# Router softmax exponentials of the experts block moved from GpSimd to ScalarE, with the launch code condensed

A Trainium2 kernel in raw Bass, reviewed for correctness before it was run.

## The reference

~~~python
import numpy as np
import jax
import jax.numpy as jnp
def _softmax(x, axis=-1):
    return jax.nn.softmax(x, axis=axis)
def _gelu(x):
    return jax.nn.gelu(x, approximate=True)
def _silu(x):
    return jax.nn.silu(x)
def _sigmoid(x):
    return jax.nn.sigmoid(x)
def _layernorm(x, axis=-1, eps=1e-05):
    m = jnp.mean(x, axis=axis, keepdims=True)
    v = jnp.var(x, axis=axis, keepdims=True)
    return (x - m) / jnp.sqrt(v + eps)
def _scatter_add(tgt, idx, src, axis=0):
    return tgt.at[idx].add(src)
def _segment_sum(src, seg, n):
    return jax.ops.segment_sum(src, seg, n)
kernel_name = 'mk_sandwich_d1_jaxref_r8_233588'
def setup_inputs(seed: int=0):
    np.random.seed(seed)
    _w = jnp.asarray
    def _L0_attn_setup():
        import jax, jax.numpy as jnp
        import numpy as np
        B, S, H = (2, 256, 128)
        NQ, NKV, HD, RANK = (16, 4, 64, 8)
        THETA = 10000.0
        LORA_SCALE = 16 / RANK
        ATTN_SCALE = 1.0 / np.sqrt(HD)
        def _lora_proj(x, W, A, Bm):
            return x @ W.T + x @ A.T @ Bm.T * LORA_SCALE
        def _rope(x, cos_h, sin_h):
            x1, x2 = (x[..., ::2], x[..., 1::2])
            return jnp.concatenate([x1 * cos_h - x2 * sin_h, x1 * sin_h + x2 * cos_h], axis=-1)
        def _forward(x, Wq, Wk, Wv, Wo, qA, qB, kA, kB, vA, vB, oA, oB):
            b, s, _ = x.shape
            q = _lora_proj(x, Wq, qA, qB).reshape(b, s, NQ, HD).transpose(0, 2, 1, 3)
            k = _lora_proj(x, Wk, kA, kB).reshape(b, s, NKV, HD).transpose(0, 2, 1, 3)
            v = _lora_proj(x, Wv, vA, vB).reshape(b, s, NKV, HD).transpose(0, 2, 1, 3)
            inv_freq = 1.0 / THETA ** (jnp.arange(0, HD, 2, dtype=jnp.float32) / HD)
            freqs = jnp.arange(s, dtype=jnp.float32)[:, None] * inv_freq[None, :]
            cos_h = jnp.cos(freqs)[None, None]
            sin_h = jnp.sin(freqs)[None, None]
            q = _rope(q, cos_h, sin_h)
            k = _rope(k, cos_h, sin_h)
            rep = NQ // NKV
            k = jnp.repeat(k, rep, axis=1)
            v = jnp.repeat(v, rep, axis=1)
            attn = jax.nn.softmax(jnp.einsum('bhqd,bhkd->bhqk', q, k) * ATTN_SCALE, axis=-1)
            out = jnp.einsum('bhqk,bhkd->bhqd', attn, v)
            out = out.transpose(0, 2, 1, 3).reshape(b, s, NQ * HD)
            return _lora_proj(out, Wo, oA, oB)
        key = jax.random.key(seed)
        ks = jax.random.split(key, 14)
        n = lambda k, shape, s: jax.random.normal(k, shape, jnp.float32) * s
        return {'x': n(ks[0], (B, S, H), 1.0), 'Wq': n(ks[1], (NQ * HD, H), 0.02), 'Wk': n(ks[2], (NKV * HD, H), 0.02), 'Wv': n(ks[3], (NKV * HD, H), 0.02), 'Wo': n(ks[4], (H, NQ * HD), 0.02), 'qA': n(ks[5], (RANK, H), 0.05), 'qB': n(ks[6], (NQ * HD, RANK), 0.05), 'kA': n(ks[7], (RANK, H), 0.05), 'kB': n(ks[8], (NKV * HD, RANK), 0.05), 'vA': n(ks[9], (RANK, H), 0.05), 'vB': n(ks[10], (NKV * HD, RANK), 0.05), 'oA': n(ks[11], (RANK, NQ * HD), 0.05), 'oB': n(ks[12], (H, RANK), 0.05)}
    _L0_attn_in = _L0_attn_setup()
    def _L0_ffn_setup():
        import jax, jax.numpy as jnp
        import numpy as np
        B, S, D = (4, 64, 128)
        E, K, H = (64, 8, 32)
        ES, HS = (2, 256)
        key = jax.random.key(seed)
        ks = jax.random.split(key, 8)
        scale = 0.02
        rn = lambda k, shape, s: jax.random.normal(k, shape, jnp.float32) * s
        return {'x': rn(ks[0], (B, S, D), 1.0), 'router_w': rn(ks[1], (D, E), scale), 'router_b': jnp.zeros((E,), jnp.float32), 'w1': rn(ks[2], (E, D, H), scale), 'b1': jnp.zeros((E, H), jnp.float32), 'w2': rn(ks[3], (E, H, D), scale), 'b2': jnp.zeros((E, D), jnp.float32), 'sw1': rn(ks[4], (ES, D, HS), scale), 'sb1': jnp.zeros((ES, HS), jnp.float32), 'sw2': rn(ks[5], (ES, HS, D), scale), 'sb2': jnp.zeros((ES, D), jnp.float32)}
    _L0_ffn_in = _L0_ffn_setup()
    _d = {'L0_attn_x': _L0_attn_in['x'], 'L0_attn_Wq': _L0_attn_in['Wq'], 'L0_attn_Wk': _L0_attn_in['Wk'], 'L0_attn_Wv': _L0_attn_in['Wv'], 'L0_attn_Wo': _L0_attn_in['Wo'], 'L0_attn_qA': _L0_attn_in['qA'], 'L0_attn_qB': _L0_attn_in['qB'], 'L0_attn_kA': _L0_attn_in['kA'], 'L0_attn_kB': _L0_attn_in['kB'], 'L0_attn_vA': _L0_attn_in['vA'], 'L0_attn_vB': _L0_attn_in['vB'], 'L0_attn_oA': _L0_attn_in['oA'], 'L0_attn_oB': _L0_attn_in['oB'], 'L0_ffn_router_w': _L0_ffn_in['router_w'], 'L0_ffn_router_b': _L0_ffn_in['router_b'], 'L0_ffn_w1': _L0_ffn_in['w1'], 'L0_ffn_b1': _L0_ffn_in['b1'], 'L0_ffn_w2': _L0_ffn_in['w2'], 'L0_ffn_b2': _L0_ffn_in['b2'], 'L0_ffn_sw1': _L0_ffn_in['sw1'], 'L0_ffn_sb1': _L0_ffn_in['sb1'], 'L0_ffn_sw2': _L0_ffn_in['sw2'], 'L0_ffn_sb2': _L0_ffn_in['sb2']}
    _x0 = _d['L0_attn_x']
    _d['L0_attn_x'] = jax.random.normal(jax.random.fold_in(jax.random.key(seed), 1), (16, 512, 128), dtype=_x0.dtype)
    del _x0
    return _d
def reference(L0_attn_x, L0_attn_Wq, L0_attn_Wk, L0_attn_Wv, L0_attn_Wo, L0_attn_qA, L0_attn_qB, L0_attn_kA, L0_attn_kB, L0_attn_vA, L0_attn_vB, L0_attn_oA, L0_attn_oB, L0_ffn_router_w, L0_ffn_router_b, L0_ffn_w1, L0_ffn_b1, L0_ffn_w2, L0_ffn_b2, L0_ffn_sw1, L0_ffn_sb1, L0_ffn_sw2, L0_ffn_sb2):
    def _L0_attn_ref(x, Wq, Wk, Wv, Wo, qA, qB, kA, kB, vA, vB, oA, oB):
        import jax, jax.numpy as jnp
        import numpy as np
        B, S, H = (2, 256, 128)
        NQ, NKV, HD, RANK = (16, 4, 64, 8)
        THETA = 10000.0
        LORA_SCALE = 16 / RANK
        ATTN_SCALE = 1.0 / np.sqrt(HD)
        def _lora_proj(x, W, A, Bm):
            return x @ W.T + x @ A.T @ Bm.T * LORA_SCALE
        def _rope(x, cos_h, sin_h):
            x1, x2 = (x[..., ::2], x[..., 1::2])
            return jnp.concatenate([x1 * cos_h - x2 * sin_h, x1 * sin_h + x2 * cos_h], axis=-1)
        def _forward(x, Wq, Wk, Wv, Wo, qA, qB, kA, kB, vA, vB, oA, oB):
            b, s, _ = x.shape
            q = _lora_proj(x, Wq, qA, qB).reshape(b, s, NQ, HD).transpose(0, 2, 1, 3)
            k = _lora_proj(x, Wk, kA, kB).reshape(b, s, NKV, HD).transpose(0, 2, 1, 3)
            v = _lora_proj(x, Wv, vA, vB).reshape(b, s, NKV, HD).transpose(0, 2, 1, 3)
            inv_freq = 1.0 / THETA ** (jnp.arange(0, HD, 2, dtype=jnp.float32) / HD)
            freqs = jnp.arange(s, dtype=jnp.float32)[:, None] * inv_freq[None, :]
            cos_h = jnp.cos(freqs)[None, None]
            sin_h = jnp.sin(freqs)[None, None]
            q = _rope(q, cos_h, sin_h)
            k = _rope(k, cos_h, sin_h)
            rep = NQ // NKV
            k = jnp.repeat(k, rep, axis=1)
            v = jnp.repeat(v, rep, axis=1)
            attn = jax.nn.softmax(jnp.einsum('bhqd,bhkd->bhqk', q, k) * ATTN_SCALE, axis=-1)
            out = jnp.einsum('bhqk,bhkd->bhqd', attn, v)
            out = out.transpose(0, 2, 1, 3).reshape(b, s, NQ * HD)
            return _lora_proj(out, Wo, oA, oB)
        return _forward(x, Wq, Wk, Wv, Wo, qA, qB, kA, kB, vA, vB, oA, oB)
    def _L0_ffn_ref(x, router_w, router_b, w1, b1, w2, b2, sw1, sb1, sw2, sb2):
        import jax, jax.numpy as jnp
        import numpy as np
        B, S, D = (4, 64, 128)
        E, K, H = (64, 8, 32)
        ES, HS = (2, 256)
        b_, s_, d_ = x.shape
        xf = x.reshape(-1, d_)
        probs = jax.nn.softmax(xf @ router_w + router_b, axis=-1)
        tw, ti = jax.lax.top_k(probs, K)
        tw = tw / jnp.sum(tw, axis=-1, keepdims=True)
        def body(acc, p):
            W1, B1, W2, B2, e = p
            h = jax.nn.silu(xf @ W1 + B1) @ W2 + B2
            cw = jnp.sum(jnp.where(ti == e, tw, 0.0), axis=-1)
            return (acc + cw[:, None] * h, None)
        routed, _ = jax.lax.scan(body, jnp.zeros_like(xf), (w1, b1, w2, b2, jnp.arange(w1.shape[0])))
        def shared_mlp(W1, B1, W2, B2):
            return jax.nn.silu(xf @ W1 + B1) @ W2 + B2
        shared = jnp.sum(jax.vmap(shared_mlp)(sw1, sb1, sw2, sb2), axis=0)
        return (routed + shared).reshape(b_, s_, d_)
    x = L0_attn_x
    x = x + _layernorm(_L0_attn_ref(_layernorm(x, axis=-1), L0_attn_Wq, L0_attn_Wk, L0_attn_Wv, L0_attn_Wo, L0_attn_qA, L0_attn_qB, L0_attn_kA, L0_attn_kB, L0_attn_vA, L0_attn_vB, L0_attn_oA, L0_attn_oB), axis=-1)
    x = x + _layernorm(_L0_ffn_ref(_layernorm(x, axis=-1), L0_ffn_router_w, L0_ffn_router_b, L0_ffn_w1, L0_ffn_b1, L0_ffn_w2, L0_ffn_b2, L0_ffn_sw1, L0_ffn_sb1, L0_ffn_sw2, L0_ffn_sb2), axis=-1)
    return x
_drawn_inputs = setup_inputs
def setup_inputs(seed=0):
    import zlib
    import numpy as np
    out = dict(_drawn_inputs(seed))
    spreads = {'L0_ffn_router_b': (0.0, 0.1),
     'L0_ffn_b1': (0.0, 0.8),
     'L0_ffn_b2': (0.0, 0.1),
     'L0_ffn_sb1': (0.0, 0.1),
     'L0_ffn_sb2': (0.0, 0.1)}
    factors = {'L0_ffn_w1': 3.416, 'L0_ffn_w2': 3.12}
    for name, (base, spread) in spreads.items():
        noise = np.random.default_rng([zlib.crc32(name.encode()), seed]).standard_normal(out[name].shape)
        drawn = base * np.exp(spread * noise) if base else spread * noise
        out[name] = jnp.asarray(drawn.astype(out[name].dtype))
    for name, factor in factors.items():
        out[name] = (out[name] * factor).astype(out[name].dtype)
    return out
~~~

## The kernel before

This version passed the check below.

Parts that the change does not touch are left out, as marked.

~~~python
import math
from contextlib import ExitStack
import concourse.bass as bass
from concourse import mybir
F32 = mybir.dt.float32
F32R = mybir.dt.float32r
ALU = mybir.AluOpType
ACT = mybir.ActivationFunctionType
AX_X = mybir.AxisListType.X
P = 128
NQ, NKV, HD, RANK = 16, 4, 64, 8
HALF = HD // 2
NE, EH, TOPK = 64, 32, 8
ES, HS = 2, 256
EPS = 1e-5
LORA_SCALE = 16 / RANK
QK_SCALE = HD ** -0.5
class Batch:
    def __init__(self, const, reg=None):
        self.const, self.reg = const, reg
        self.parity = const % 2
    def plus(self, n):
        return Batch(self.const + n, self.reg)
    def index(self):
        return self.const if self.reg is None else self.reg * 2 + self.const
    def nth(self, per_batch, k):
        base = self.const * per_batch + k
        return base if self.reg is None else self.reg * (2 * per_batch) + base
    def has(self, per_batch, k):
        return self.const * per_batch + k > 0
def attention_block(nc, ctx, args, x1_dram):
    x, Wq, Wk, Wv, Wo, qA, qB, kA, kB, vA, vB, oA, oB, cos_t, sin_t, ident_d, sel_d = args
    NB, S, D = x.shape
    TT = S // P
    UNITS = NQ * TT
    GROUPS = UNITS // 4
    PAIRS = NQ // 2
    QKV = (NQ + 2 * NKV) * HD
    OCH = QKV // P
    PROJ = TT * (QKV // 512)
    assert D == P and S == 512 and NB % 2 == 0 and NB >= 4
    def sb(name, shape, dt=F32):
        return ctx.enter_context(nc.sbuf_tensor(name, shape, dt))
    def psum(name):
        return ctx.enter_context(nc.psum_tensor(name, [P, 512], F32))
    def sem(name):
        return ctx.enter_context(nc.semaphore(name))
    q_stack = [sb(f"q_stack{i}", [P, NQ, S], F32R) for i in range(2)]
    k_stack = [sb(f"k_stack{i}", [P, NKV, 2, S], F32R) for i in range(2)]
    v_sb = [sb(f"v_sb{i}", [P, TT, NKV * HD]) for i in range(2)]
    probs = sb("probs", [P, 4, S])
    probs_t = [sb(f"probs_t{i}", [P, 2, 4, 2 * P]) for i in range(2)]
    o_t = sb("o_t", [P, PAIRS, S])
    wqkv_hi = sb("wqkv_hi", [P, QKV], F32R)
# ... lines 55 to 134 left out
    def unit(u):
        g = u // 4
        pair, half = g // 2, g % 2
        qt = 2 * half + u % 4 // 2
        return pair * 2 + u % 2, qt
    def bank_of(u):
        return 1 if u == UNITS - 1 else u % 3
    def before_in_bank(u):
        return {0: -4, 1: -1, 2: -2, UNITS - 1: UNITS - 3}.get(u, u - 3)
    jobs = [("proj", 0), ("proj", 1)]
    for n in range(PROJ):
        if n + 2 < PROJ:
            jobs.append(("proj", n + 2))
        jobs += [("turn", n, 0), ("turn", n, 1)]
    job_at = {}
    for j, job in enumerate(jobs):
        job_at.setdefault(6 + j * 3 // 2, []).append((j, job))
    JOBS = len(jobs)
    job_of = {job: j for j, job in enumerate(jobs)}
    assert max(job_at) < UNITS - 4
    PREP_PE = 1 + JOBS
    step_of = {job: u for u, here in job_at.items() for _, job in here}
    split_at = {}
    for n in range(PROJ):
        split_at.setdefault(max(step_of["proj", n] + 2, step_of["turn", n - 2, 1] + 1 if n >= 2 else 0), []).append(n)
    POST_INV, POST_SCALE = 2, 3
    POST_PROJ = POST_SCALE + PAIRS
    POST_Y = POST_PROJ + PAIRS
    PER_POST_PE = 1 + PAIRS + 1
    def lora_of(o):
        return 0 if o < 8 else 1 if o < 10 else 2
    x_tiles = x.rearrange("b (t p) d -> p (b t) d", p=P)
    x1_tiles = x1_dram.rearrange("b (t p) d -> p (b t) d", p=P)
    block = ctx.enter_context(nc.Block())
    def slots(eng, slot):
        slot(Batch(0), first=True, left=NB - 1)
        slot(Batch(1), left=NB - 2)
        if NB > 4:
            with eng.Fori(0, NB // 2 - 2) as i:
                slot(Batch(2, i), left=2)
                slot(Batch(3, i), left=2)
# ... lines 176 to 178 left out
    def _(sp):
# ... lines 180 to 215 left out
        sp.wait_ge(x1_stored, 16 * NB)
    @block.gpsimd
    def _(pool):
        nc.gpsimd.memset(minus_half[:], -0.5)
        nc.gpsimd.memset(eps[:], EPS).then_inc(ready_pool, 1)
        pool.wait_ge(ready_pool, 1)
        def rstd_of(which, b, stat, done, chain_value):
            pool.wait_ge(stat, b.nth(1, 1))
            nc.gpsimd.tensor_tensor(rstd[:, which, :], mean_var[:, which, :, 1], eps[:], ALU.add).then_inc(pool_chain, 1)
            pool.wait_ge(pool_chain, chain_value)
            nc.gpsimd.tensor_tensor(rstd[:, which, :], rstd[:, which, :], minus_half[:], ALU.pow).then_inc(done, 1)
        def rotate_and_split(c, n):
            col, r = n % 3, n % 2
# ... lines 229 to 231 left out
            s4 = rs[:, 0:heads * HD].rearrange("p (h e i) -> p h e i", e=2, i=HALF)
            pool.wait_ge(roped, c.nth(PROJ, n + 1))
            nc.gpsimd.tensor_tensor(c4[:, :, 0, :], c4[:, :, 0, :], s4[:, :, 1, :], ALU.subtract)
            nc.gpsimd.tensor_tensor(c4[:, :, 1, :], c4[:, :, 1, :], s4[:, :, 0, :], ALU.add).then_inc(rope_sum, 1)
            pool.wait_ge(split_hi, c.nth(PROJ, n + 1))
            if col < 2:
                o3 = out[:].rearrange("p (h w) -> p h w", h=heads)
                nc.gpsimd.tensor_tensor(o3[:, :, HD:2 * HD], rc[:].rearrange("p (h w) -> p h w", h=heads),
                                        o3[:, :, 0:HD], ALU.subtract).then_inc(split_lo, 1)
            else:
                o4 = out[:].rearrange("p (h c w) -> p h c w", h=heads, c=4)
                src = rc[:, 0:heads * HD].rearrange("p (h w) -> p h w", h=heads).unsqueeze(2).to_broadcast([P, heads, 2, HD])
                nc.gpsimd.tensor_tensor(o4[:, :, 2:4, :], src, o4[:, :, 0:2, :], ALU.subtract).then_inc(split_lo, 1)
        def slot(b, left=0, first=False):
            if left:
                rstd_of(0, b.plus(1), prep_stat, prep_rstd, 2 if first else b.nth(2, 1))
            for n in range(PROJ):
                if left:
                    rotate_and_split(b.plus(1), n)
                if n == 4 and not first:
                    rstd_of(1, b.plus(-1), post_stat, post_rstd, b.nth(2, 2 if left else 1))
        rstd_of(0, Batch(0), prep_stat, prep_rstd, 1)
        for n in range(PROJ):
            rotate_and_split(Batch(0), n)
        slots(pool, slot)
        rstd_of(1, Batch(NB - 1), post_stat, post_rstd, 2 * NB)
    @block.scalar
    def _(act):
        act.wait_ge(set_pe, 1)
        nc.scalar.activation(lora_b[:, 0:4, :], ps_scores[0][0:RANK, :], ACT.Copy, scale=LORA_SCALE)
        nc.scalar.activation(lora_b[:, 4:8, :], ps_scores[1][0:RANK, :], ACT.Copy, scale=LORA_SCALE)
        nc.scalar.activation(lora_b[:, 8:12, :], ps_scores[2][0:RANK, :], ACT.Copy, scale=LORA_SCALE)
        nc.scalar.activation(lora_b[:, 12, :], ps_turned[0][0:RANK, 0:P], ACT.Copy, scale=LORA_SCALE).then_inc(set_act, 1)
        act.wait_ge(set_pe, 2)
        for n in range(3):
            for c0, c1, is_v in ((0, 512, False),) if n < 2 else ((0, 256, False), (256, 512, True)):
# ... lines 268 to 272 left out
        ins.then_inc(set_act, 1)
        act.wait_ge(set_pe, 3)
        nc.scalar.activation(wo_t[:, 0:4, :], ps_turned[1][:].rearrange("p (c d) -> p c d", c=4), ACT.Copy)
        nc.scalar.activation(wo_t[:, 4:8, :], ps_out[:].rearrange("p (c d) -> p c d", c=4), ACT.Copy).then_inc(set_act, 1)
        def x_hi(c):
            act.wait_ge(prep_pe, c.nth(PREP_PE, 1))
            nc.scalar.activation(xt_hi[:], ps_prep[:], ACT.Copy).then_inc(xt_hi_done, 1)
        def split_high(c, n):
            col, r = n % 3, n % 2
            act.wait_ge(rope_sum, c.nth(PROJ, n + 1))
            before = job_of["turn", (n - 2) % PROJ, 1] + 2 - (PREP_PE if n < 2 else 0)
            if c.has(PREP_PE, before):
                act.wait_ge(prep_pe, c.nth(PREP_PE, before))
            if col < 2:
                o3 = qk_split[r][:].rearrange("p (h w) -> p h w", h=8)
# ... lines 288 to 293 left out
        def exp(b, u):
            head, qt = unit(u)
            act.wait_ge(maxed, b.nth(UNITS, u + 1))
            if b.has(UNITS, u - 3):
                act.wait_ge(turned, b.nth(UNITS, u - 3))
            nc.scalar.activation(probs[:, u % 4, :], ps_scores[bank_of(u)][:], ACT.Exp,
                                 bias=neg_max[:, u % 4:u % 4 + 1],
                                 accum_out=sums[b.parity][:, qt, head:head + 1]).then_inc(exped, 1)
        def copy_turned(b, u):
            g = u // 4
            act.wait_ge(turned, b.nth(UNITS, u + 1))
            if u % 4 == 0 and b.has(GROUPS, g - 1):
                act.wait_ge(attended, b.nth(GROUPS, g - 1))
            qo = u % 4 // 2 * P
            nc.scalar.activation(probs_t[g % 2][:, u % 2, :, qo:qo + P],
                                 ps_turned[u % 2][:].rearrange("p (k q) -> p k q", k=4), ACT.Copy).then_inc(turned_out, 1)
        def copy_out(b, pair):
            act.wait_ge(attended, b.nth(GROUPS, 2 * pair + 2))
            if b.has(PAIRS, pair + 1 - PAIRS):
                act.wait_ge(projected, b.nth(PAIRS, pair + 1 - PAIRS))
            nc.scalar.activation(o_t[:, pair, :], ps_out[:], ACT.Copy).then_inc(o_copied, 1)
        def inverse_hi(a):
            act.wait_ge(post_pe, a.nth(PER_POST_PE, 1))
            nc.scalar.activation(inv_hi[:], ps_post[0:NQ, :], ACT.Copy).then_inc(inv_hi_done, 1)
        def copy_y(a):
            act.wait_ge(projected, a.nth(PAIRS, PAIRS))
            nc.scalar.activation(y_t[:], ps_post[:], ACT.Copy).then_inc(y_copied, 1)
        def slot(b, left=0, first=False):
            for u in range(UNITS):
                if u >= 12 and (u - 12) % 8 == 0:
                    copy_out(b, (u - 12) // 8)
                if u + 2 < UNITS:
# ... lines 326 to 328 left out
                copy_turned(b, u)
                if not first and u == POST_INV:
                    inverse_hi(b.plus(-1))
                if not first and u == POST_Y:
                    copy_y(b.plus(-1))
                if left and u == 4:
                    x_hi(b.plus(1))
                if left:
# ... lines 337 to 343 left out
        exp(Batch(0), 1)
        slots(act, slot)
        inverse_hi(Batch(NB - 1))
        copy_y(Batch(NB - 1))
    @block.vector
    def _(dve):
# ... lines 350 to 363 left out
        def normalise(which, out, src, t):
            return nc.vector.tensor_scalar(out[:, t, :], src[:, t, :], mean_var[:, which, t, 0:1], rstd[:, which, t:t + 1],
                                           ALU.subtract, ALU.mult)
        def norm_x(c):
# ... lines 368 to 440 left out
        def slot(b, left=0, first=False):
            for u in range(UNITS):
                if u + 3 < UNITS:
                    maxima(b, u + 3)
                elif left:
                    maxima(b.plus(1), u + 3 - UNITS)
                if left and u == 0:
                    norm_x(b.plus(1))
                if left and u == 2:
                    norm_x_out(b.plus(1))
                if left and u == 4:
                    x_lo(b.plus(1))
                if left:
# ... lines 454 to 484 left out
    def _(pe):
# ... lines 486 to 551 left out
        def attend(b, g, k):
            pair, half = g // 2, g % 2
            if k == 0:
                pe.wait_ge(turned_out, b.nth(UNITS, 4 * g + 4))
                if half == 0 and b.has(PAIRS, pair):
                    pe.wait_ge(o_copied, b.nth(PAIRS, pair))
            for j in range(2):
# ... lines 559 to 587 left out
        def slot(b, left=0, first=False):
            for u in range(UNITS):
# ... lines 590 to 594 left out
                if u >= 4:
                    attend(b, u // 4 - 1, u % 4)
                if left and u == 3:
                    turn_x(b.plus(1))
                if left:
# ... lines 600 to 613 left out
        c = Batch(0)
        turn_x(c)
        for j, job in enumerate(jobs):
            do_job(c, j, job)
        for u in range(3):
            scores(c, u)
        slots(pe, slot)
        a = Batch(NB - 1)
        inverse_rows(a)
        for pair in range(PAIRS):
            spread_inverse(a, pair)
        for pair in range(PAIRS):
            project(a, pair)
        turn_y(a)
def experts_block(nc, ctx, args, x1_dram, out):
    router_w, router_b, w1, b1, w2, b2, sw1, sb1, sw2, sb2, ident_d = args
    NB, S, D = x1_dram.shape
    TT = S // P
    EC = NE * EH // P
    EPC = P // EH
    SC = ES * HS // P
    CHUNKS = EC + SC
    assert D == P and CHUNKS % 4 == 0
    def sb(name, shape, dt=F32):
        return ctx.enter_context(nc.sbuf_tensor(name, shape, dt))
    def psum(name):
        return ctx.enter_context(nc.psum_tensor(name, [P, 512], F32))
    def sem(name):
        return ctx.enter_context(nc.semaphore(name))
    w1_sb = sb("w1_sb", [P, CHUNKS * P])
    w1_hi = sb("w1_hi", [P, CHUNKS * P], F32R)
    w1_lo = sb("w1_lo", [P, CHUNKS * P], F32R)
    w2_sb = sb("w2_sb", [P, CHUNKS, D])
    bias_rows = sb("bias_rows", [CHUNKS + ES, P])
    bias_cols = sb("bias_cols", [P, CHUNKS + ES])
    sb2_sum = sb("sb2_sum", [P, 1])
    b2_sb = sb("b2_sb", [P, D])
    b2_hi = sb("b2_hi", [P, D], F32R)
    b2_lo = sb("b2_lo", [P, D], F32R)
    router_sb = sb("router_sb", [P, NE])
    router_bias = sb("router_bias", [P, NE])
    spread_raw = sb("spread_raw", [P, EC * P])
    spread = sb("spread", [P, EC * P], F32R)
    ident2 = sb("ident2", [P, P])
    xe_in = sb("xe_in", [P, TT, D])
    xe_norm = sb("xe_norm", [P, TT, D])
    xe_t = sb("xe_t", [P, S])
    xe_hi = [sb(f"xe_hi{i}", [P, S], F32R) for i in range(2)]
    xe_lo = [sb(f"xe_lo{i}", [P, S], F32R) for i in range(2)]
    weight_t = [sb(f"weight_t{i}", [P, S], F32R) for i in range(2)]
    hidden = sb("hidden", [P, 4, S])
    gated = sb("gated", [P, 4, S])
    logits = sb("logits", [P, TT, NE])
    euler = sb("euler", [P, TT, NE])
    expo = sb("expo", [P, TT, NE])
    chosen = sb("chosen", [P, TT, NE])
    weights = sb("weights", [P, TT, NE])
    weight_split = sb("weight_split", [P, TT, 2, NE])
    top8 = sb("top8", [P, TT, TOPK])
    small = sb("small", [P, 5, TT])
    ye_t = sb("ye_t", [P, S])
    xe_again = sb("xe_again", [P, TT, D])
    out_sb = sb("out_sb", [P, TT, D])
    stats = sb("stats2", [P, 2, TT, 6])
    mean_var = sb("mean_var2", [P, 2, TT, 2])
    rstd = sb("rstd2", [P, 2, TT])
    minus_half = sb("minus_half2", [P, TT])
    eps = sb("eps2", [P, TT])
    ps_hidden = [psum(f"ps_hidden{i}") for i in range(2)]
    ps_weight = [psum(f"ps_weight{i}") for i in range(2)]
    ps_y = [psum(f"ps_y{i}") for i in range(2)]
    ps_prep = psum("ps_prep2")
    ps_post = psum("ps_post2")
    loaded_small = sem("loaded_small")
    loaded_w1 = sem("loaded_w1")
    loaded_w2 = sem("loaded_w2")
    set_pool = sem("set_pool")
    set_pe2 = sem("set_pe2")
    set_act2 = sem("set_act2")
    set_dve2 = sem("set_dve2")
    xe_loaded = sem("xe_loaded")
    norm_dve = sem("norm_dve")
    norm_stat = sem("norm_stat")
    norm_rstd = sem("norm_rstd")
    pool_chain2 = sem("pool_chain2")
    prep_pe2 = sem("prep_pe2")
    xe_copied = sem("xe_copied")
    split_dve = sem("split_dve")
    route_dve = sem("route_dve")
    route_exp = sem("route_exp")
    weight_ready = sem("weight_ready")
    up_done = sem("up_done")
    activated = sem("activated")
    weighted = sem("weighted")
    down_done = sem("down_done")
    ye_copied = sem("ye_copied")
    post_pe2 = sem("post_pe2")
    post_stat2 = sem("post_stat2")
    post_rstd2 = sem("post_rstd2")
    post_dve2 = sem("post_dve2")
    xe_again_loaded = sem("xe_again_loaded")
    out_done = sem("out_done")
    out_stored = sem("out_stored")
    N_STATS, N_OUT, N_TURN, N_SPLIT, R_LOGITS, R_SHIFT = 0, 1, 2, 3, 4, 5
    R_PROBS, R_TOP, R_MATCH, R_PICK, R_WEIGH, R_LO, R_TURN, R_COPY = 8, 9, 10, 11, 12, 13, 14, 15
    Y_TURN, Y_STATS, Y_OUT = 1, 2, 5
    PREP_PE = 3
    ROUTE = 11
    x1_tiles = x1_dram.rearrange("b (t p) d -> p (b t) d", p=P)
    out_tiles = out.rearrange("b (t p) d -> p (b t) d", p=P)
    block = ctx.enter_context(nc.Block())
    def slots(eng, slot):
        slot(Batch(0), first=True, left=NB - 1)
        slot(Batch(1), left=NB - 2)
        if NB > 4:
            with eng.Fori(0, NB // 2 - 2) as i:
                slot(Batch(2, i), left=2)
                slot(Batch(3, i), left=2)
        slot(Batch(NB - 2), left=1)
        slot(Batch(NB - 1), left=0)
    @block.sync
    def _(sp):
        sp.dma_start(xe_in[:], x1_tiles[:, 0:TT, :]).then_inc(xe_loaded, 16)
        sp.dma_start(ident2[:], ident_d).then_inc(loaded_small, 16)
        sp.dma_start(router_sb[:], router_w).then_inc(loaded_small, 16)
        sp.dma_start(router_bias[:], router_b.partition_broadcast(P)).then_inc(loaded_small, 16)
        sp.dma_start(bias_rows[0:EC, :], b1.rearrange("(c e) h -> c (e h)", e=EPC)).then_inc(loaded_small, 16)
        sp.dma_start(bias_rows[EC:CHUNKS, :], sb1.rearrange("e (c h) -> (e c) h", h=P)).then_inc(loaded_small, 16)
        sp.dma_start(bias_rows[CHUNKS:CHUNKS + ES, :], sb2).then_inc(loaded_small, 16)
        sp.dma_start(b2_sb[0:NE, :], b2).then_inc(loaded_small, 16)
        sp.dma_start(b2_sb[NE:2 * NE, :], b2).then_inc(loaded_small, 16)
        sp.dma_start(w1_sb[:, 0:EC * P].rearrange("d (e h) -> d e h", e=NE), w1.rearrange("e d h -> d e h")).then_inc(loaded_w1, 16)
        sp.dma_start(w1_sb[:, EC * P:CHUNKS * P].rearrange("d (e h) -> d e h", e=ES), sw1.rearrange("e d h -> d e h")).then_inc(loaded_w1, 16)
        sp.dma_start(w2_sb[:, 0:EC, :], w2.rearrange("(c e) h d -> (e h) c d", e=EPC)).then_inc(loaded_w2, 16)
        sp.dma_start(w2_sb[:, EC:CHUNKS, :], sw2.rearrange("e (c h) d -> h (e c) d", h=P)).then_inc(loaded_w2, 16)
        def load_x1(c):
            sp.wait_ge(norm_dve, c.nth(1, 0))
            sp.dma_start(xe_in[:], x1_tiles[:, bass.ds(c.index() * TT, TT), :]).then_inc(xe_loaded, 16)
        def load_again(a):
            if a.has(1, 0):
                sp.wait_ge(out_done, a.nth(1, 0))
            sp.dma_start(xe_again[:], x1_tiles[:, bass.ds(a.index() * TT, TT), :]).then_inc(xe_again_loaded, 16)
        def store(a):
            sp.wait_ge(out_done, a.nth(1, 1))
            sp.dma_start(out_tiles[:, bass.ds(a.index() * TT, TT), :], out_sb[:]).then_inc(out_stored, 16)
        def slot(b, left=0, first=False):
            if left >= 2:
                load_x1(b.plus(2))
            if not first:
                load_again(b.plus(-1))
                store(b.plus(-1))
        load_x1(Batch(1))
        slots(sp, slot)
        load_again(Batch(NB - 1))
        store(Batch(NB - 1))
        sp.wait_ge(out_stored, 16 * NB)
    @block.gpsimd
    def _(pool):
        nc.gpsimd.memset(minus_half[:], -0.5)
        nc.gpsimd.memset(eps[:], EPS)
        nc.gpsimd.memset(euler[:], math.e)
        nc.gpsimd.memset(spread_raw[:], 0.0).then_inc(set_pool, 1)
        pool.wait_ge(set_pool, 1)
        view = spread_raw[:].rearrange("p (c e h) -> p c e h", c=EC, e=EPC)
        for half in range(2):
            nc.gpsimd.affine_select(out=view, in_=view, compare_op=ALU.not_equal, fill=1.0, base=-half * NE,
                                    pattern=[[-EPC, EC], [-1, EPC], [0, EH]], channel_multiplier=1).then_inc(set_pool, 1)
            pool.wait_ge(set_pool, 2 + half)
        def rstd_of(which, b, stat, done, chain_value):
            pool.wait_ge(stat, b.nth(1, 1))
            nc.gpsimd.tensor_tensor(rstd[:, which, :], mean_var[:, which, :, 1], eps[:], ALU.add).then_inc(pool_chain2, 1)
            pool.wait_ge(pool_chain2, chain_value)
            nc.gpsimd.tensor_tensor(rstd[:, which, :], rstd[:, which, :], minus_half[:], ALU.pow).then_inc(done, 1)
        def exponentials(c):
            pool.wait_ge(route_dve, c.nth(ROUTE, 3))
            nc.gpsimd.tensor_tensor(expo[:], euler[:], logits[:], ALU.pow).then_inc(route_exp, 1)
        def slot(b, left=0, first=False):
            if left:
                rstd_of(0, b.plus(1), norm_stat, norm_rstd, 2 if first else b.nth(2, 1))
            if not first:
                rstd_of(1, b.plus(-1), post_stat2, post_rstd2, b.nth(2, 2 if left else 1))
            if left:
                exponentials(b.plus(1))
        rstd_of(0, Batch(0), norm_stat, norm_rstd, 1)
        exponentials(Batch(0))
        slots(pool, slot)
        rstd_of(1, Batch(NB - 1), post_stat2, post_rstd2, 2 * NB)
    @block.scalar
    def _(act):
        act.wait_ge(set_pe2, 1)
        nc.scalar.activation(bias_cols[:], ps_post[:, 0:CHUNKS + ES], ACT.Copy).then_inc(set_act2, 1)
        act.wait_ge(set_act2, 1)
        act.wait_ge(set_dve2, 1)
        def copy_x(c):
            act.wait_ge(prep_pe2, c.nth(PREP_PE, 1))
            if c.has(2, 0):
                act.wait_ge(split_dve, c.nth(2, 0))
            nc.scalar.activation(xe_t[:], ps_prep[:], ACT.Copy).then_inc(xe_copied, 1)
        def activate(b, c):
            act.wait_ge(up_done, b.nth(CHUNKS, c + 1))
            if c < EC:
                if b.has(EC, max(c - 3, 0)):
                    act.wait_ge(weighted, b.nth(EC, max(c - 3, 0)))
                dst = hidden
            else:
                act.wait_ge(down_done, b.nth(CHUNKS, c - 3))
                dst = gated
            nc.scalar.activation(dst[:, c % 4, :], ps_hidden[c % 2][:], ACT.Silu, bias=bias_cols[:, c:c + 1]).then_inc(activated, 1)
        def copy_y(b):
            act.wait_ge(down_done, b.nth(CHUNKS, CHUNKS))
            if b.has(1, 0):
                act.wait_ge(post_pe2, b.nth(1, 0))
            nc.scalar.activation(ye_t[:], ps_y[b.parity][:], ACT.Identity, bias=sb2_sum[:, 0:1]).then_inc(ye_copied, 1)
        def slot(b, left=0, first=False):
            for c in range(CHUNKS):
                if not first and c == 0:
                    copy_y(b.plus(-1))
                if c + 2 < CHUNKS:
                    activate(b, c + 2)
                elif left:
                    activate(b.plus(1), c + 2 - CHUNKS)
                if left and c == N_TURN:
                    copy_x(b.plus(1))
        copy_x(Batch(0))
        activate(Batch(0), 0)
        activate(Batch(0), 1)
        slots(act, slot)
        copy_y(Batch(NB - 1))
    @block.vector
    def _(dve):
        def variance(which, src, stat):
            for t in range(TT):
                nc.vector.bn_stats(stats[:, which, t, :], src[:, t, :])
            dve.drain()
            for t in range(TT):
                last = nc.vector.bn_aggr(mean_var[:, which, t, :], stats[:, which, t, :])
            last.then_inc(stat, 1)
        def normalise(which, out, src, t):
            return nc.vector.tensor_scalar(out[:, t, :], src[:, t, :], mean_var[:, which, t, 0:1], rstd[:, which, t:t + 1],
                                           ALU.subtract, ALU.mult)
        def norm_x(c):
            dve.wait_ge(xe_loaded, c.nth(16, 16))
            variance(0, xe_in, norm_stat)
        def norm_out(c):
            dve.wait_ge(norm_rstd, c.nth(1, 1))
            if c.has(PREP_PE, 1 - PREP_PE):
                dve.wait_ge(prep_pe2, c.nth(PREP_PE, 1 - PREP_PE))
            for t in range(TT):
                last = normalise(0, xe_norm, xe_in, t)
            last.then_inc(norm_dve, 1)
        def split_x(c):
            dve.wait_ge(xe_copied, c.nth(1, 1))
            if c.has(CHUNKS, -CHUNKS):
                dve.wait_ge(up_done, c.nth(CHUNKS, -CHUNKS))
            nc.vector.tensor_copy(xe_hi[c.parity][:], xe_t[:]).then_inc(split_dve, 1)
            dve.wait_ge(split_dve, c.nth(2, 1))
            nc.vector.tensor_tensor(xe_lo[c.parity][:], xe_t[:], xe_hi[c.parity][:].bitcast(F32), ALU.subtract).then_inc(split_dve, 1)
        def per_token(k):
            return small[:, k, :].unsqueeze(2).to_broadcast([P, TT, NE])
        def shift_logits(c):
            dve.wait_ge(prep_pe2, c.nth(PREP_PE, 2))
            bias = router_bias[:].unsqueeze(1).to_broadcast([P, TT, NE])
            nc.vector.tensor_tensor(logits[:], ps_prep[:, 0:TT * NE].rearrange("p (t e) -> p t e", t=TT), bias, ALU.add).then_inc(route_dve, 1)
            dve.wait_ge(route_dve, c.nth(ROUTE, 1))
            nc.vector.reduce_max(small[:, 0, :], logits[:], AX_X, negate=True).then_inc(route_dve, 1)
            dve.wait_ge(route_dve, c.nth(ROUTE, 2))
            nc.vector.tensor_tensor(logits[:], logits[:], per_token(0), ALU.add).then_inc(route_dve, 1)
        def probabilities(c):
            dve.wait_ge(route_exp, c.nth(1, 1))
            nc.vector.reduce_sum(small[:, 1, :], expo[:], AX_X).then_inc(route_dve, 1)
            dve.wait_ge(route_dve, c.nth(ROUTE, 4))
            nc.vector.reciprocal(small[:, 2, :], small[:, 1, :]).then_inc(route_dve, 1)
            dve.wait_ge(route_dve, c.nth(ROUTE, 5))
            nc.vector.tensor_tensor(expo[:], expo[:], per_token(2), ALU.mult).then_inc(route_dve, 1)
        def top(c):
            dve.drain()
            for t in range(TT):
                last = nc.vector.max(top8[:, t, :], expo[:, t, :])
            last.then_inc(route_dve, 1)
        def match(c):
            dve.wait_ge(route_dve, c.nth(ROUTE, 7))
            nc.vector.reduce_sum(small[:, 3, :], top8[:], AX_X)
            for t in range(TT):
                last = nc.vector.match_replace(chosen[:, t, :], top8[:, t, :], expo[:, t, :], -1.0)
            last.then_inc(route_dve, 1)
        def pick(c):
            dve.wait_ge(route_dve, c.nth(ROUTE, 8))
            nc.vector.scalar_tensor_tensor(weights[:], chosen[:], 0.0, expo[:], ALU.is_lt, ALU.mult)
            nc.vector.reciprocal(small[:, 4, :], small[:, 3, :]).then_inc(route_dve, 1)
        def weigh(c):
            dve.wait_ge(route_dve, c.nth(ROUTE, 9))
            nc.vector.tensor_tensor(weights[:], weights[:], per_token(4), ALU.mult).then_inc(route_dve, 1)
            dve.wait_ge(route_dve, c.nth(ROUTE, 10))
            if c.has(PREP_PE, 0):
                dve.wait_ge(prep_pe2, c.nth(PREP_PE, 0))
# ... lines 909 to 912 left out
        def copy_weights(c):
            dve.wait_ge(prep_pe2, c.nth(PREP_PE, 3))
            if c.has(CHUNKS, -CHUNKS):
                dve.wait_ge(down_done, c.nth(CHUNKS, -CHUNKS))
            nc.vector.tensor_copy(weight_t[c.parity][:], ps_prep[:]).then_inc(route_dve, 1)
        def weigh_hidden(b, c):
            dve.wait_ge(activated, b.nth(CHUNKS, c + 1))
# ... lines 920 to 936 left out
        ROUTER = {N_STATS: norm_x, N_OUT: norm_out, N_SPLIT: split_x, R_SHIFT: shift_logits, R_PROBS: probabilities,
                  R_TOP: top, R_MATCH: match, R_PICK: pick, R_WEIGH: weigh, R_LO: weigh_lo, R_COPY: copy_weights}
        def slot(b, left=0, first=False):
            for c in range(CHUNKS):
# ... lines 941 to 943 left out
                elif left:
                    weigh_hidden(b.plus(1), c + 2 - CHUNKS)
                if left and c in ROUTER:
                    ROUTER[c](b.plus(1))
                if not first and c == Y_STATS:
                    y_stats(b.plus(-1))
                if not first and c == Y_OUT:
                    y_out(b.plus(-1))
        c = Batch(0)
# ... lines 953 to 981 left out
    def _(pe):
        mm, turn = nc.tensor.matmul, nc.tensor.transpose
        def turn_x(c):
            pe.wait_ge(norm_dve, c.nth(1, 1))
            if c.has(ROUTE, 0):
                pe.wait_ge(route_dve, c.nth(ROUTE, 0))
            for t in range(TT):
                last = turn(ps_prep[:, t * P:(t + 1) * P], xe_norm[:, t, :], ident2[:])
            last.then_inc(prep_pe2, 1)
        def make_logits(c):
            pe.wait_ge(xe_copied, c.nth(1, 1))
            for t in range(TT):
                last = mm(ps_prep[:, t * NE:(t + 1) * NE], xe_t[:, t * P:(t + 1) * P], router_sb[:], start=True, stop=True)
            last.then_inc(prep_pe2, 1)
        def turn_weights(c):
# ... lines 997 to 1000 left out
        def up(b, c):
            if c == 0:
                pe.wait_ge(split_dve, b.nth(2, 2))
                pe.wait_ge(route_dve, b.nth(ROUTE, ROUTE))
            if b.has(CHUNKS, c - 1):
                pe.wait_ge(activated, b.nth(CHUNKS, c - 1))
# ... lines 1007 to 1028 left out
        def turn_y(a):
            pe.wait_ge(ye_copied, a.nth(1, 1))
            if a.has(1, 0):
                pe.wait_ge(post_dve2, a.nth(1, 0))
            for t in range(TT):
                last = turn(ps_post[:, t * P:(t + 1) * P], ye_t[:, t * P:(t + 1) * P], ident2[:])
            last.then_inc(post_pe2, 1)
        def slot(b, left=0, first=False):
            for c in range(CHUNKS):
                down(b, c)
                if c + 2 < CHUNKS:
                    up(b, c + 2)
                elif left:
                    up(b.plus(1), c + 2 - CHUNKS)
                if left and c == N_TURN:
                    turn_x(b.plus(1))
                if left and c == R_LOGITS:
                    make_logits(b.plus(1))
                if left and c == R_TURN:
                    turn_weights(b.plus(1))
                if not first and c == Y_TURN:
                    turn_y(b.plus(-1))
        pe.wait_ge(loaded_small, 8 * 16)
        turn(ps_post[:, 0:CHUNKS + ES], bias_rows[:], ident2[0:CHUNKS + ES, 0:CHUNKS + ES]).then_inc(set_pe2, 1)
        c = Batch(0)
        turn_x(c)
        make_logits(c)
        turn_weights(c)
        pe.wait_ge(set_dve2, 6)
        pe.wait_ge(loaded_w2, 32)
        up(c, 0)
        up(c, 1)
        slots(pe, slot)
        turn_y(Batch(NB - 1))
def layer_kernel(nc, x, Wq, Wk, Wv, Wo, qA, qB, kA, kB, vA, vB, oA, oB, router_w, router_b,
                 w1, b1, w2, b2, sw1, sb1, sw2, sb2, cos_t, sin_t, ident_d, sel_d, out):
    x1_dram = nc.dram_tensor("x_after_attention", x.shape, F32, kind="Internal").ap()
    with ExitStack() as ctx:
        attention_block(nc, ctx, (x, Wq, Wk, Wv, Wo, qA, qB, kA, kB, vA, vB, oA, oB, cos_t, sin_t, ident_d, sel_d), x1_dram)
    with ExitStack() as ctx:
        experts_block(nc, ctx, (router_w, router_b, w1, b1, w2, b2, sw1, sb1, sw2, sb2, ident_d), x1_dram, out)
_INS = ['L0_attn_x', 'L0_attn_Wq', 'L0_attn_Wk', 'L0_attn_Wv', 'L0_attn_Wo', 'L0_attn_qA', 'L0_attn_qB', 'L0_attn_kA',
        'L0_attn_kB', 'L0_attn_vA', 'L0_attn_vB', 'L0_attn_oA', 'L0_attn_oB', 'L0_ffn_router_w', 'L0_ffn_router_b',
        'L0_ffn_w1', 'L0_ffn_b1', 'L0_ffn_w2', 'L0_ffn_b2', 'L0_ffn_sw1', 'L0_ffn_sb1', 'L0_ffn_sw2', 'L0_ffn_sb2']
def _constants(seq):
    import numpy as np
    inv_freq = (1.0 / np.float32(10000.0) ** (np.arange(0, HD, 2, dtype=np.float32) / np.float32(HD))).astype(np.float32)
    freqs = np.arange(seq, dtype=np.float32)[:, None] * inv_freq[None, :]
    def tiled(a):
        return np.ascontiguousarray(a.astype(np.float32).reshape(seq // P, P, HALF).transpose(1, 0, 2))
    pair_head = np.arange(NQ * HD) // HD
    sel = (np.arange(NQ)[:, None] == pair_head[None, :]).astype(np.float32)
    return {'cos': tiled(np.cos(freqs)), 'sin': tiled(np.sin(freqs)), 'ident': np.eye(P, dtype=np.float32), 'sel': sel}
def _build(arrays_in):
    import numpy as _np
    import concourse.bacc as _bacc
    from concourse import mybir as _mybir
    nc = _bacc.Bacc("TRN2", target_bir_lowering=False, num_devices=1)
    arrays, args = {}, []
    for name in _INS:
        a = _np.ascontiguousarray(arrays_in[name])
        arrays[f"in_{name}_dram"] = a
    for name, a in _constants(arrays_in['L0_attn_x'].shape[1]).items():
        arrays[f"const_{name}_dram"] = a
    for name, a in arrays.items():
        args.append(nc.dram_tensor(name, a.shape, _mybir.dt.from_np(a.dtype), kind="ExternalInput").ap())
    shape = arrays_in['L0_attn_x'].shape
    args.append(nc.dram_tensor("out_0_dram", shape, _mybir.dt.float32, kind="ExternalOutput").ap())
    layer_kernel(nc, *args)
    return nc, arrays
def kernel(**inputs):
    from concourse.bass_utils import run_bass_kernel_spmd as _run
    nc, arrays = _build(inputs)
    r = _run(nc, [arrays], core_ids=[0])
    return r.results[0]["out_0_dram"]
~~~

## The change

The router's exponentials were computed on GpSimd as a power with base e, which needed a constant tile filled with e. The change computes them on ScalarE with its own Exp function, in a new step R_EXP at chunk 6, and drops the constant tile and its memset. Per batch, GpSimd in the experts block keeps only the two rstd chains. The build helper is folded into `kernel` with the same tensors in the same order.

~~~diff
--- before.py
+++ after.py
@@ -1,5 +1,4 @@
-import math
 from contextlib import ExitStack
 import concourse.bass as bass
 from concourse import mybir
 F32 = mybir.dt.float32
@@ -663,9 +662,8 @@
     weight_t = [sb(f"weight_t{i}", [P, S], F32R) for i in range(2)]
     hidden = sb("hidden", [P, 4, S])
     gated = sb("gated", [P, 4, S])
     logits = sb("logits", [P, TT, NE])
-    euler = sb("euler", [P, TT, NE])
     expo = sb("expo", [P, TT, NE])
     chosen = sb("chosen", [P, TT, NE])
     weights = sb("weights", [P, TT, NE])
     weight_split = sb("weight_split", [P, TT, 2, NE])
@@ -713,9 +711,9 @@
     post_dve2 = sem("post_dve2")
     xe_again_loaded = sem("xe_again_loaded")
     out_done = sem("out_done")
     out_stored = sem("out_stored")
-    N_STATS, N_OUT, N_TURN, N_SPLIT, R_LOGITS, R_SHIFT = 0, 1, 2, 3, 4, 5
+    N_STATS, N_OUT, N_TURN, N_SPLIT, R_LOGITS, R_SHIFT, R_EXP = 0, 1, 2, 3, 4, 5, 6
     R_PROBS, R_TOP, R_MATCH, R_PICK, R_WEIGH, R_LO, R_TURN, R_COPY = 8, 9, 10, 11, 12, 13, 14, 15
     Y_TURN, Y_STATS, Y_OUT = 1, 2, 5
     PREP_PE = 3
     ROUTE = 11
@@ -770,9 +768,8 @@
     @block.gpsimd
     def _(pool):
         nc.gpsimd.memset(minus_half[:], -0.5)
         nc.gpsimd.memset(eps[:], EPS)
-        nc.gpsimd.memset(euler[:], math.e)
         nc.gpsimd.memset(spread_raw[:], 0.0).then_inc(set_pool, 1)
         pool.wait_ge(set_pool, 1)
         view = spread_raw[:].rearrange("p (c e h) -> p c e h", c=EC, e=EPC)
         for half in range(2):
@@ -783,20 +780,14 @@
             pool.wait_ge(stat, b.nth(1, 1))
             nc.gpsimd.tensor_tensor(rstd[:, which, :], mean_var[:, which, :, 1], eps[:], ALU.add).then_inc(pool_chain2, 1)
             pool.wait_ge(pool_chain2, chain_value)
             nc.gpsimd.tensor_tensor(rstd[:, which, :], rstd[:, which, :], minus_half[:], ALU.pow).then_inc(done, 1)
-        def exponentials(c):
-            pool.wait_ge(route_dve, c.nth(ROUTE, 3))
-            nc.gpsimd.tensor_tensor(expo[:], euler[:], logits[:], ALU.pow).then_inc(route_exp, 1)
         def slot(b, left=0, first=False):
             if left:
                 rstd_of(0, b.plus(1), norm_stat, norm_rstd, 2 if first else b.nth(2, 1))
             if not first:
                 rstd_of(1, b.plus(-1), post_stat2, post_rstd2, b.nth(2, 2 if left else 1))
-            if left:
-                exponentials(b.plus(1))
         rstd_of(0, Batch(0), norm_stat, norm_rstd, 1)
-        exponentials(Batch(0))
         slots(pool, slot)
         rstd_of(1, Batch(NB - 1), post_stat2, post_rstd2, 2 * NB)
     @block.scalar
     def _(act):
@@ -818,8 +809,11 @@
             else:
                 act.wait_ge(down_done, b.nth(CHUNKS, c - 3))
                 dst = gated
             nc.scalar.activation(dst[:, c % 4, :], ps_hidden[c % 2][:], ACT.Silu, bias=bias_cols[:, c:c + 1]).then_inc(activated, 1)
+        def exponentials(c):
+            act.wait_ge(route_dve, c.nth(ROUTE, 3))
+            nc.scalar.activation(expo[:], logits[:], ACT.Exp).then_inc(route_exp, 1)
         def copy_y(b):
             act.wait_ge(down_done, b.nth(CHUNKS, CHUNKS))
             if b.has(1, 0):
                 act.wait_ge(post_pe2, b.nth(1, 0))
@@ -833,9 +827,12 @@
                 elif left:
                     activate(b.plus(1), c + 2 - CHUNKS)
                 if left and c == N_TURN:
                     copy_x(b.plus(1))
+                if left and c == R_EXP:
+                    exponentials(b.plus(1))
         copy_x(Batch(0))
+        exponentials(Batch(0))
         activate(Batch(0), 0)
         activate(Batch(0), 1)
         slots(act, slot)
         copy_y(Batch(NB - 1))
@@ -1078,26 +1075,19 @@
         return np.ascontiguousarray(a.astype(np.float32).reshape(seq // P, P, HALF).transpose(1, 0, 2))
     pair_head = np.arange(NQ * HD) // HD
     sel = (np.arange(NQ)[:, None] == pair_head[None, :]).astype(np.float32)
     return {'cos': tiled(np.cos(freqs)), 'sin': tiled(np.sin(freqs)), 'ident': np.eye(P, dtype=np.float32), 'sel': sel}
-def _build(arrays_in):
+def kernel(**inputs):
     import numpy as _np
     import concourse.bacc as _bacc
     from concourse import mybir as _mybir
+    from concourse.bass_utils import run_bass_kernel_spmd as _run
     nc = _bacc.Bacc("TRN2", target_bir_lowering=False, num_devices=1)
-    arrays, args = {}, []
-    for name in _INS:
-        a = _np.ascontiguousarray(arrays_in[name])
-        arrays[f"in_{name}_dram"] = a
-    for name, a in _constants(arrays_in['L0_attn_x'].shape[1]).items():
-        arrays[f"const_{name}_dram"] = a
-    for name, a in arrays.items():
-        args.append(nc.dram_tensor(name, a.shape, _mybir.dt.from_np(a.dtype), kind="ExternalInput").ap())
-    shape = arrays_in['L0_attn_x'].shape
+    arrays = {f"in_{name}_dram": _np.ascontiguousarray(inputs[name]) for name in _INS}
+    shape = inputs['L0_attn_x'].shape
+    arrays.update({f"const_{name}_dram": a for name, a in _constants(shape[1]).items()})
+    args = [nc.dram_tensor(name, a.shape, _mybir.dt.from_np(a.dtype), kind="ExternalInput").ap()
+            for name, a in arrays.items()]
     args.append(nc.dram_tensor("out_0_dram", shape, _mybir.dt.float32, kind="ExternalOutput").ap())
     layer_kernel(nc, *args)
-    return nc, arrays
-def kernel(**inputs):
-    from concourse.bass_utils import run_bass_kernel_spmd as _run
-    nc, arrays = _build(inputs)
     r = _run(nc, [arrays], core_ids=[0])
     return r.results[0]["out_0_dram"]
~~~

## The check

The check is the build for the chip, then a run in the instruction-level simulator with its race detector on. The run must end, and the outputs must be finite and agree with the reference within bounds. The ways it can end:

A. it passes
B. a data race: two accesses to the same memory (SBUF, PSUM or DRAM) that nothing orders, a PSUM bank conflict among them
C. a semaphore race: a wait that different increments can meet, or an increment or clear that is not ordered with a wait and can change what the wait sees
D. deadlock or hang: instructions wait on each other for ever, whether the build finds the cycle, the simulator stops, or the run times out
E. NaN or inf turns up in an output or on the way
F. wrong values: finite, but they differ from the reference by more than the check allows
G. a read of memory that was never written or still holds another tile's data, or an access out of bounds
H. the build refuses the kernel: no space, an operand or instruction that the hardware rules do not allow, or a check of the builder such as low-precision accumulation
I. the chip stops the program with an error

## The review, before the run

**Deadlock (riskiest, because ScalarE also feeds the expert pipeline).**
- With 16 routed and 4 shared chunks, CHUNKS is 20. At c = 6 ScalarE issues `activate(b, 8)` and then blocks in `act.wait_ge(route_dve, c.nth(ROUTE, 3))`.
- The third increment comes from `shift_logits` in VectorE's step 5. Just before it VectorE has `weigh_hidden(b, 7)`, which needs chunk 7 activated; ScalarE did that at c = 5.
- `shift_logits` also needs `prep_pe2` from `make_logits`, in TensorE's step 4. That step needs `xe_copied`, which ScalarE raised at c = 2.
- `activate(b, 8)` needs `up(b, 8)` in TensorE's step 6, which depends only on earlier activations and on weighted chunks up to 6.
- VectorE's own wait on `route_exp` comes at step 8, after `weigh_hidden(b, 10)`. That chunk is activated at ScalarE's c = 8, past the exponentials. Every edge points back in step order, so no cycle appears.
- `y_out`, with its own waits, follows `shift_logits` within step 5 and cannot hold it back.

**Prologue.** ScalarE runs `copy_x(Batch(0))`, `exponentials(Batch(0))`, then `activate`. The first `up` waits for `route_dve` at 11, which needs the exponentials first, so this order is the required one. ScalarE's wait on `set_dve2` comes before all of it and is unchanged.

**Counts.**
- `route_exp` gets one increment in the prologue and one per slot with `left` nonzero, NB in all. VectorE waits for `c.nth(1, 1)`.
- ScalarE is now the only incrementer. Batch k+1 cannot increment until `route_dve` reaches 11(k+1)+3, which VectorE passes only after consuming batch k.
- In the `Fori`, `Batch(2, i).plus(1)` gives 22i + 36 and `Batch(3, i).plus(1)` gives 22i + 47. Both are right for batches 2i+3 and 2i+4.
- `pool_chain2` and `set_pool` values are unchanged, since the removed memset and power raised neither of them.

**Buffers.**
- `logits`: VectorE writes it and ScalarE reads it after increment 3. The next overwrite follows VectorE's wait on `route_exp`.
- `expo`: ScalarE overwrites it only after the next batch's increment 3. That lies beyond the previous batch's `pick`, its last reader, whose reciprocal raises increment 9. GpSimd had exactly these guards before.
- `rstd` and `mean_var`: GpSimd no longer waits on the router, but each chain still waits for `norm_stat` or `post_stat2`. VectorE raises those after its earlier normalise in program order. `norm_out` waits for `norm_rstd` directly. `y_out`, whose body is not shown, ran at step 5 before `probabilities` at step 8, so it could not have leaned on the old GpSimd `route_exp`.
- PSUM: the new instruction touches only SBUF, and the bank handoffs keep their waits.

**Operands and build.**
- Both tiles are [128, 4, 64] fp32 and contiguous. This is the first visible non-Copy activation without an explicit bias tile, so it rests on the default zero bias, an ordinary use of the call.
- Exp and Silu may sit in different table sets. The Trainium skill's "ScalarE: Activation LUTs" page says a pass inserts a load wherever an activation needs one, so a switch costs microseconds.
- `euler` and `math` have no other use in the visible code.
- The launch code keeps the order: inputs, then cos, sin, ident, sel, then the output.

**Numerics.** The maximum is subtracted first, so arguments are at most zero and cannot overflow. Logits have a spread near 0.25, so exponentials stay well above underflow. The typical gap between ranks 8 and 9 is about 0.02. A smooth relative error near 1e-5 moves neighbouring logits together, so only pairs astride a table segment edge could swap rank. Division by the sum and by the top-8 sum is unchanged.

**Least trusted place.** `nc.scalar.activation(expo[:], logits[:], ACT.Exp)`: its default bias, its table switch and its effect on close top-8 choices. None of the three yields a concrete failure.

Chances: A 91%, B 1%, C 1%, D 2%, E 0.5%, F 3%, G 0.5%, H 1%, I 0%.
Forecast: A.

## The result

The version passed the check.

## Which parts matter

Each of these was run through the same check:

- the change without its part at lines 1 to 1 (from `import math`) of the kernel before: passed the check
- the change without its part at lines 822 to 838 (from `def copy_y(b):`) of the kernel before: deadlocked ("DeadlockException: Deadlock detected! / simulate(): machine quiescent with 26 timeline(s) still parked — deadlock: /   core 0 I-12700: parked on SemWait { wait: SyncWait { sync_type: semaphore, id: 147, ant_name: Some("norm_dve"), wait_mode: sem_ge_imm, wait_value: Some(2), wait_reg: None }, receive_overhead_ns: 0 }")

## Why

The change moves one producer of `route_exp` from GpSimd to ScalarE. For that to hold, the new producer must signal as often as before and must not wait on something that waits on it, and the buffers' guards must still stand.

**Which run decides.** Without the part at lines 822 to 838, ScalarE has neither `exponentials` nor its two calls. GpSimd's version is gone too, so nothing visible raises `route_exp`, and that run deadlocked.
- The message names a wait for `norm_dve` at 2. Two visible waits have that value: SP's `load_x1(Batch(2))` in its first slot, and TensorE's `turn_x(Batch(1))`.
- TensorE's `up(c, 0)` comes before that `turn_x` and waits for `route_dve` at 11. Increments 4 onward follow VectorE's `dve.wait_ge(route_exp, c.nth(1, 1))`. So the named waiter should be SP.
- The holder is `norm_out(Batch(1))`, at step 1 of VectorE's first slot. Batch 0's routing, which must precede it in VectorE's prologue (left out), stops at `route_exp` 1. That reading is an inference, because the message does not name `route_exp`.

**Prologue order.** ScalarE runs `exponentials(Batch(0))` before `activate(Batch(0), 0)`. That `activate` waits for `up_done`, and `up(c, 0)` waits for `route_dve` at 11. Swapping the two ScalarE calls would put ScalarE behind TensorE, TensorE behind VectorE, and VectorE behind the exponentials (not run).

**Position inside the slot.** ScalarE's step 6 issues `activate(b, 8)`, then waits for `route_dve` increment 3, which VectorE raises in `shift_logits` at step 5. VectorE's wait for `route_exp` comes at step 8.
- With R_EXP at 4, ScalarE would wait before `activate(b, 7)` at its step 5.
- VectorE's step 5 would call `weigh_hidden(b, 7)` before `shift_logits`, if the left-out branch has the form of the shown `elif`. Each would then wait for the other (not run).

**Counts.** With NB = 16 there is one prologue call and 15 slots with `left` nonzero: 1 + 1 + 6 × 2 + 1. That gives 16 increments for VectorE's 16 waits. In the `Fori`, the `route_dve` waits are 22i + 36 and 22i + 47, which are 11k + 3 for batches 2i+3 and 2i+4.

**Buffers.**
- `logits` is read by ScalarE after increment 3. VectorE overwrites it only after passing `route_exp` for that batch.
- `expo` is rewritten by ScalarE only after the next batch's increment 3, which VectorE issues after `pick`, its last visible reader.
- The race detector reported nothing in the two runs that passed.

**Numbers.** `shift_logits` adds the negated maximum, so every argument of the new `ACT.Exp` is at most zero. The outputs agreed within bounds.

**Removed import.** Keeping `import math` also passed, so that line does not bear on the result.

**Not settled.** The margin around R_EXP = 6, the other parts taken alone, the size of the output error, and whether the move saves time.

## On a chip

The Trainium skill's "ScalarE: Activation LUTs" page measures exp as off by up to 165 ULP on trn2 for inputs in [1, 2) and computes up to 187 ULP from the tables over [-10, 10], so a token whose eighth and ninth probabilities nearly tie could choose another expert; nothing shown says how closely the simulator models that table. The same page puts a switch between table sets at about 2.66 µs, and nothing shown tells whether Exp and Silu share a set.

## The review in hindsight

The forecast was right. The deciding steps were the two placements. For the prologue the review argued that the first `up` "waits for `route_dve` at 11, which needs the exponentials first". For the slot it lined up ScalarE's step 6 against VectorE's steps 5 and 8. The run without the ScalarE part deadlocked, which fits that dependence.

The counts, and the guards on `logits` and `expo` in the visible code, hold when rechecked for NB = 16.

One small weakness: it stated "Just before it VectorE has `weigh_hidden(b, 7)`" as read, though the branch that issues it is among the left-out lines. The shown `elif` makes this likely, but it was an inference and should have been marked as one. It called `y_out`'s body unseen, which was the right treatment.

## What to carry to other kernels

When one step of a chain moves to another engine, write down the new engine's order around it and check that everything ahead of it can finish without its own result. Do this for the prologue as well as the loop: here, with the new producer left out, the run stopped with 26 timelines parked, and the wait it named was on another semaphore, `norm_dve`. Then count the moved signal over prologue and slots against its waits, and check that the old guards still cover each buffer the step reads or overwrites.
